# A change to a kernel

A Trainium2 kernel in raw Bass. Each change is traced through the code before it is run; then its result is given, and at the end why.

## The inputs

The reference program's inputs, by name, type and shape:

~~~text
x: float32 [1, 128, 128]
ctx_1024: float32 [1, 2048, 128]
mask_Bx1x1xS2_if1: int32 [1, 1, 1, 2048]
L0_xattn_w_sim: float32 [384]
L0_xattn_b_sim: float32 [1]
L0_xattn_W_qv: float32 [512, 128]
L0_xattn_b_qv: float32 [128]
L0_attn_Wq: float32 [128, 128]
L0_attn_bq: float32 [128]
L0_attn_Wk: float32 [128, 128]
L0_attn_bk: float32 [128]
L0_attn_Wv: float32 [128, 128]
L0_attn_bv: float32 [128]
L0_attn_Wo: float32 [128, 128]
L0_attn_bo: float32 [128]
L0_ffn_q_w: float32 [128, 128]
L0_ffn_q_b: float32 [128]
L0_ffn_k_w: float32 [128, 64]
L0_ffn_k_b: float32 [64]
L0_ffn_v_w: float32 [128, 64]
L0_ffn_v_b: float32 [64]
L0_ffn_o_w: float32 [128, 128]
L0_ffn_o_b: float32 [128]
L0_ffn_router_w: float32 [128, 8]
L0_ffn_router_b: float32 [8]
L0_ffn_w1: float32 [8, 128, 256]
L0_ffn_b1: float32 [8, 256]
L0_ffn_w2: float32 [8, 256, 128]
L0_ffn_b2: float32 [8, 128]
L1_xattn_Wq: float32 [128, 128]
L1_xattn_bq: float32 [128]
L1_xattn_Wk: float32 [128, 128]
L1_xattn_bk: float32 [128]
L1_xattn_Wv: float32 [128, 128]
L1_xattn_bv: float32 [128]
L1_xattn_Wo: float32 [128, 128]
L1_xattn_bo: float32 [128]
L1_attn_qkv_weight: float32 [384, 128]
L1_attn_proj_weight: float32 [128, 128]
L1_attn_proj_bias: float32 [128]
L1_ffn_q_nw: float32 [255, 128]
L1_ffn_q_nb: float32 [255]
L1_ffn_q_w1: float32 [256, 128, 16]
L1_ffn_q_b1: float32 [256, 16]
L1_ffn_q_w2: float32 [256, 16, 128]
L1_ffn_q_b2: float32 [256, 128]
L1_ffn_k_nw: float32 [255, 128]
L1_ffn_k_nb: float32 [255]
L1_ffn_k_w1: float32 [256, 128, 16]
L1_ffn_k_b1: float32 [256, 16]
L1_ffn_k_w2: float32 [256, 16, 128]
L1_ffn_k_b2: float32 [256, 128]
L1_ffn_v_nw: float32 [255, 128]
L1_ffn_v_nb: float32 [255]
L1_ffn_v_w1: float32 [256, 128, 16]
L1_ffn_v_b1: float32 [256, 16]
L1_ffn_v_w2: float32 [256, 16, 128]
L1_ffn_v_b2: float32 [256, 128]
L1_ffn_f_nw: float32 [255, 128]
L1_ffn_f_nb: float32 [255]
L1_ffn_f_w1: float32 [256, 128, 16]
L1_ffn_f_b1: float32 [256, 16]
L1_ffn_f_w2: float32 [256, 16, 128]
L1_ffn_f_b2: float32 [256, 128]
L2_xattn_W_q: float32 [128, 128]
L2_xattn_W_k: float32 [128, 128]
L2_xattn_W_v: float32 [128, 128]
L2_xattn_W_o: float32 [128, 128]
L2_xattn_b_o: float32 [128]
L2_attn_Wqkv: float32 [384, 128]
L2_attn_Wout: float32 [128, 128]
L2_attn_Wpos: float32 [16, 4]
L2_attn_coeffs: float32 [4, 101]
L2_ffn_ln1_scale: float32 [128]
L2_ffn_ln1_bias: float32 [128]
L2_ffn_w_qkv: float32 [128, 384]
L2_ffn_b_qkv: float32 [384]
L2_ffn_w_attnproj: float32 [128, 128]
L2_ffn_b_attnproj: float32 [128]
L2_ffn_ln2_scale: float32 [128]
L2_ffn_ln2_bias: float32 [128]
L2_ffn_w_gate: float32 [128, 8]
L2_ffn_b_gate: float32 [8]
L2_ffn_w_fc: float32 [8, 128, 512]
L2_ffn_b_fc: float32 [8, 512]
L2_ffn_w_fcproj: float32 [8, 512, 128]
L2_ffn_b_fcproj: float32 [8, 128]
L3_xattn_w_kv: float32 [128, 2048]
L3_xattn_w_q: float32 [128, 1024]
L3_xattn_w_out1: float32 [1024, 128]
L3_xattn_w_out2: float32 [128, 128]
L3_xattn_gamma: float32 [128]
L3_attn_Wq: float32 [128, 128]
L3_attn_Wk: float32 [128, 128]
L3_attn_Wv: float32 [128, 128]
L3_attn_Wm1: float32 [32, 128]
L3_attn_bm1: float32 [32]
L3_attn_Wm2: float32 [16, 32]
L3_attn_bm2: float32 [16]
L3_attn_Wproj: float32 [128, 128]
L3_attn_Wfc: float32 [512, 128]
L3_attn_Wcp: float32 [128, 512]
L3_ffn_conf_w: float32 [8, 128]
L3_ffn_conf_b: float32 [8]
L3_ffn_gate_w: float32 [8, 512, 128]
L3_ffn_up_w: float32 [8, 512, 128]
L3_ffn_down_w: float32 [8, 128, 512]
L3_ffn_wealth: float32 [8]
~~~

## The kernel

This version passes the check below. Parts that the changes do not touch are left out, as marked.

~~~python
from contextlib import ExitStack
import numpy as np
import concourse.bass as bass
from concourse import mybir
F32 = mybir.dt.float32
BF16 = mybir.dt.bfloat16
F32R = mybir.dt.float32r
I32 = mybir.dt.int32
ALU = mybir.AluOpType
ACT = mybir.ActivationFunctionType
AX = mybir.AxisListType
P = 128
CTX = 2048
KT_N = CTX // P
BANK = 512
NB = CTX // BANK
H = 16
E = 8
LEAVES = 256
NODES = LEAVES - 1
DEPTH = 8
LW = 16
LEAF1 = LW * P + LW
LEAF = LEAF1 + LW * P + P
WARM = 30
EPS = 1e-5
HIDDEN = -2.0 ** 99
PAIRS = H // 2
PW = 18
VW = PAIRS * PW
QUADS = H // 4
# ... lines 32 to 38 stand in the diff
         ("hm4", H), ("bm8", P), ("bm4", P), ("before", E * E), ("gather", 15 * 16),
         ("flip", P), ("hm32", 4), ("hm32m", 4), ("strip", 2 * P - 8),
# ... lines 41 to 45 left out
ROWS = [("b_sim", 1), ("w1", P), ("l0x_b", P), ("l0a_bq", P), ("l0a_bk", P), ("l0a_bv", P), ("l0a_bo", P),
# ... lines 47 to 66 left out
class Steps:
    def __init__(self, sem):
        self.sem, self.order, self.value, self.taken = sem, [], {}, 0
    def plan(self, *names):
        for n in names:
            assert n not in self.value, n
            self.order.append(n)
            self.value[n] = len(self.order)
    def at(self, name):
        return self.value[name]
    def now(self, name):
        assert self.order[self.taken] == name, (self.order[self.taken], name)
        self.taken += 1
        return 1
def build(nc, dram, out, scratch):
    ctx = ExitStack()
    with ctx:
        def sb(name, shape, dt=F32):
            return ctx.enter_context(nc.sbuf_tensor(name, shape, dt))
        def sem(name):
            return ctx.enter_context(nc.semaphore(name))
        ps = ctx.enter_context(nc.psum_tensor("banks", [P, 8, BANK], F32))
        tiles = {n: sb("p_" + n, [P, width(PACKS[n])]) for n in ("first", "const", "cols", "w_a")}
        rows_t = sb("p_rows", [P, width(ROWS)])
        REG = 8192
        region_at = -(-nc.sbuf_base // 32) * 32
# ... lines 93 to 98 stand in the diff
        probsT_at = -(-nc.sbuf_base // 32) * 32
        probsT = sb("probsT", [P, 4, BANK])
# ... lines 101 to 114 left out
        one = sb("one", [P, P])
# ... lines 116 to 143 left out
        at = {}
        for n, pack in (*((n, PACKS[n]) for n in tiles), ("rows", ROWS)):
            base = rows_t if n == "rows" else tiles[n]
            o = 0
            for name, w in pack:
                at[name if n != "w_a" else "w_" + name] = base[:, o:o + w]
                o += w
        def inside(base, pack):
            o = base
            for name, w in PACKS[pack]:
# ... lines 154 to 160 stand in the diff
        inside(0, "w_l2f")
        inside(inside(w_b_at, "w_b"), "w_c")
        inside(0, "w_l3f")
        inside(2 * REG, "w_l3d")
# ... lines 165 to 168 left out
        keys_r = {"l1x": over("keys_l1x", [P, 4, CTX], region_at + 4 * REG),
                  "l2x": over("keys_l2x", [P, 4, CTX], region_at + 8 * REG)}
        query_r = over("query_r", [P, CTX], sbq_at)
        query_lo = over("query_lo", [P, CTX], region_at + 8 * REG)
        ctx_hi = over("ctx_hi", [P, CTX], region_at + 8 * REG + 4 * CTX)
        ctx_lo = over("ctx_lo", [P, CTX], region_at + 8 * REG + 8 * CTX)
        rows_hi = over("rows_hi", [P, CTX], probsT_at)
        rows_lo = over("rows_lo", [P, CTX], values_at)
        weights_hi = over("weights_hi", [P, KT_N, 2, P], region_at)
        weights_lo = over("weights_lo", [P, KT_N, 2, P], region_at + 4 * 2 * CTX)
        w_vo = region[:, 2 * REG + 3 * CTX:3 * REG]
        b2rows = sbq[:, 8 * P:]
        ident = at["ident"]
        T, V, A, G = (Steps(sem(n)) for n in ("tensor_steps", "vector_steps", "scalar_steps", "gpsimd_steps"))
        PS, PU, PV, PX = (Steps(sem(n)) for n in ("peak_scores", "turned_scores", "weighed_units", "turned_shifts"))
        VM, VL, VQ, VO = (Steps(sem(n)) for n in ("peaks_found", "quad_peaks", "shifts_placed", "quads_taken"))
# ... lines 185 to 191 stand in the diff
        load_n = {}
        stored = sem("stored")
# ... lines 194 to 207 left out
        parts = {"pe": [], "dve": [], "act": [], "pool": [], "sp": []}
# ... lines 209 to 213 left out
        def mm(o, lhsT, rhs, start=True, stop=True):
            return nc.tensor.matmul(o, lhsT, rhs, start=start, stop=stop)
        def tr(o, i, n=P):
            return nc.tensor.transpose(o, i, ident[0:n, 0:n])
        def bc(ap, axis, shape):
# ... lines 219 to 230 stand in the diff
                    for g in range(4):
                        row = 32 * g + 8 * part
                        load(f"keys_{tag}{t}", keys_r[tag][row:row + 8, t, :].bitcast(F32).rearrange("p (a b) -> p a b", a=2),
                             src[32 * t + 8 * g:32 * t + 8 * g + 8, :].rearrange("p (a b) -> p a b", a=2))
        def load(name, dst, src):
            load_n[name] = load_n.get(name, 0) + 16
            nc.sync.dma_start(dst, src).then_inc(loads[name], 16)
        def loaded(eng, name):
            count = 12 if name.startswith("keys_") else {"node": 2, "rows_l1x": 4, "rows_l2x": 4}.get(name, 1)
            eng.wait_ge(loads[name], 16 * count)
        @on("sp")
        def _(sp):
            load("x", xs[:, 0, :], dram["x"])
            load("first", tiles["first"][:, :], dram["first"])
            load("mask", keysT[96:97, :].bitcast(I32), dram["mask"])
            load("cols", tiles["cols"][:, :], dram["cols"])
            load("ctxT", ctxT[:, :], dram["ctxT"])
            load("rows", rows_t[:, :], dram["rows"].partition_broadcast(P))
            load("ctx", values, dram["ctx"])
            load("w_a", tiles["w_a"][:, :], dram["w_a"])
            load("const", tiles["const"][:, :], dram["const"])
            sp.wait_ge(V.sem, V.at("mask.row"))
            sp.wait_ge(A.sem, A.at(("shown", 3)))
            for g in range(4):
                load("rows_l1x", keys_r["l1x"][32 * g + 24:32 * g + 25, :, :].bitcast(F32),
# ... lines 256 to 272 stand in the diff
            sp.wait_ge(V.sem, V.at("l1f.x"))
            hankel = bass.AP(scratch.tensor, 0, [[1, P], [255, H], [1, P]])
            load("bias", biases.rearrange("p (h t) -> p h t", h=H), hankel)
            sp.wait_ge(V.sem, V.at("l2x.o"))
            load("ctx2", values[:, :, 0:P], dram["ctx"])
            load("l2f_b2", b2rows, dram["l2f_b2"].partition_broadcast(P))
            sp.wait_ge(T.sem, T.at(("l3x", "pv", H // 2 - 1, 3)))
            load("w_l3f", region[:, 0:REG], dram["w_l3f"])
            sp.wait_ge(T.sem, T.at(("l3x", "w", H - 1)))
            load("w_l3d", region[:, 2 * REG:2 * REG + width(W_L3D)], dram["w_l3d"])
        def keep(n, bank):
            for _ in range(n):
                mm(ps[:, bank, 0:P], identb[:, :], identb[:, :])
# ... lines 286 to 288 left out
        def norm_vector(dve, tag, src, eps=EPS):
# ... lines 290 to 292 left out
            dve.wait_ge(G.sem, G.at(tag + ".rstd"))
            nc.vector.tensor_scalar(xn[:, :], src, mv[:, 0:1], mv[:, 3:4], ALU.subtract,
                                    ALU.mult).then_inc(V.sem, V.now(tag + ".xn"))
        def norm_gpsimd(pool, tag):
            pool.wait_ge(V.sem, V.at(tag + ".var"))
            nc.gpsimd.tensor_tensor(mv[:, 3:4], mv[:, 2:3], half[:, 0:1], ALU.pow).then_inc(G.sem, G.now(tag + ".rstd"))
# ... lines 299 to 301 left out
        def turn_tensor(pe, tag, src, ready, bank=7, n=P):
            pe.wait_ge(V.sem, V.at(ready))
            tr(ps[0:n, bank, 0:P], src, P).then_inc(T.sem, T.now(tag + ".turned"))
        def turn_vector(dve, tag, dst, bank=7, n=P):
            dve.wait_ge(T.sem, T.at(tag + ".turned"))
            nc.vector.tensor_copy(dst[0:n, :], ps[0:n, bank, 0:P]).then_inc(V.sem, V.now(tag + ".T"))
# ... lines 308 to 353 left out
        def ctx_tensor(pe, tag, nh, score, weigh_tile, last=None):
            def scores(h, *quarters):
                if h == nh:
                    return
                for b in quarters:
                    n = NB * h + b - RING
                    if n >= 0:
                        pe.wait_ge(A.sem, A.at((tag, "x", n // NB, n % NB)))
# ... lines 362 to 393 left out
        def evacuate(eng, tag, g, c):
# ... lines 395 to 397 left out
            if c < SCALAR_TURNS:
                nc.scalar.copy(probsT[:, c, :], ps[:, 5 + c % 2, :]).then_inc(A.sem, A.now((tag, "e", g, c)))
# ... lines 400 to 429 left out
        def sums_vector(dve, tag, nh, dst):
            dve.wait_ge(A.sem, A.at((tag, "x", nh - 1, NB - 1)))
# ... lines 432 to 443 left out
        def heads_tensor(pe, tag, base, q, k, wv):
            for bank, o in ((4, q), (5, k)):
                for t in range(4):
                    m = mm(ps[:, bank, t * P:(t + 1) * P], base[:, o + 8 * t:o + 8 * t + P], xnT[:, :])
                m.then_inc(T.sem, T.now(tag + (".q" if bank == 4 else ".k")))
            mm(ps[:, 6, 0:P], xnT[:, :], wv).then_inc(T.sem, T.now(tag + ".v"))
        def biases_tensor(bank):
            for i in range(4):
                rows = 64 if i < 2 else P
                m = mm(ps[:, bank, 4 * i:4 * i + 4], (pick4 if i < 2 else pick8)[0:rows, :], own_bias[0:rows, i, :])
            m.then_inc(T.sem, T.now("biases"))
        def self_tensor(pe, tag, first=None):
# ... lines 456 to 488 left out
        def self_vector(dve, tag, scale):
            for g in range(4):
# ... lines 491 to 498 left out
                nc.vector.tensor_tensor(probs[:, 1, g * BANK:(g + 1) * BANK].rearrange("p (h t) -> p h t", h=4), s,
                                        bc(nmax[:, 4 * g:4 * g + 4], 2, [P, 4, P]),
                                        ALU.subtract).then_inc(V.sem, V.now((tag, "sub", g)))
# ... lines 502 to 505 left out
            nc.vector.tensor_copy(probs[:, 1, 0:BANK], U).then_inc(V.sem, V.now(tag + ".gathered"))
# ... lines 507 to 509 left out
        def self_scalar(act, tag, scale):
# ... lines 511 to 521 left out
            for g in (1, 3):
                act.wait_ge(T.sem, T.at((tag, "t", g)))
                nc.scalar.copy(probsT[:, g, :], ps[:, 4 + g % 2, :]).then_inc(A.sem, A.now((tag, "e", g)))
        def queries_scalar(act, tag, which, scale=1.0):
            act.wait_ge(T.sem, T.at(tag + ".q"))
            if which is None:
                nc.scalar.activation(probs[:, 0, 0:BANK], ps[:, 4, :], ACT.Copy, scale=scale).then_inc(
# ... lines 529 to 541 left out
            vl(dve, nc.vector.tensor_tensor(small2[:, :], small2[:, :], at["before"], ALU.mult))
# ... lines 543 to 555 left out
        def moe_tensor(pe, tag, w_in, w_gate, w_out, xT, per, midway=None):
# ... lines 557 to 607 left out
        def _(pool):
# ... lines 609 to 613 left out
            nc.gpsimd.memset(vaug[:, 0:H * 9], 1.0).then_inc(G.sem, G.now("const"))
# ... lines 615 to 618 left out
        def hidden_vector(dve, g):
            z = shared[96:97, :]
            vl(dve, nc.vector.tensor_reduce(seen[96:97, 0:1], z, AX.X, ALU.min))
            nc.vector.tensor_scalar(seen[96:97, 1:2], seen[96:97, 0:1], -1.0, 1.0, ALU.mult,
                                    ALU.add).then_inc(V.sem, V.now("mask.any"))
            dve.wait_ge(V.sem, V.at("mask.any"))
            nc.vector.tensor_scalar(keysT[96:97, :], z, seen[96:97, 1:2], HIDDEN, ALU.mult,
                                    ALU.mult).then_inc(V.sem, V.now("mask.row"))
            loaded(dve, "rows")
            nc.vector.tensor_tensor(xb[:, :], xs[:, x_at["l0x"], :], at["l0x_b"], ALU.add)
            vl(dve, nc.vector.tensor_tensor_reduce(tC[:, :], xn[:, :], at["w1"], 1.0, 0.0, ALU.mult, ALU.add,
                                                   small4[:, 0:1]))
# ... lines 631 to 646 left out
        def l0x():
# ... lines 648 to 669 left out
            def _(pe):
                oneb = one[:, :].bitcast(BF16)[:, 0:P]
                pe.wait_ge(G.sem, G.at("const"))
# ... lines 673 to 689 left out
                mm(ps[:, 0, 128:129], tC[0:1, :], one[0:1, 0:1]).then_inc(T.sem, T.now("l0x.batt"))
# ... lines 691 to 701 left out
            def _(dve):
                loaded(dve, "x")
                dve.wait_ge(G.sem, G.at("const"))
# ... lines 705 to 712 left out
                nc.vector.tensor_tensor(s[:, 2:3], s[:, 1:2], nmax[:, 0:1],
                                        ALU.subtract).then_inc(V.sem, V.now("l0x.t"))
# ... lines 715 to 737 left out
            def _(act):
                act.wait_ge(G.sem, G.at("const"))
                for t in range(4):
                    nc.scalar.copy(keys_r["l1x"][:, t, :].rearrange("p (a b) -> p a b", b=P),
                                   bc(one[:, :], 1, [P, KT_N, P])).then_inc(A.sem, A.now(("shown", t)))
# ... lines 743 to 747 left out
            def _(pool):
# ... lines 749 to 752 left out
                nc.gpsimd.tensor_copy(causalb[:, :], at["causal"]).then_inc(G.sem, G.now("prelude"))
# ... lines 754 to 774 left out
                nc.gpsimd.memset(values_t[:, 0:KT_N * VW].rearrange("p (u w) -> p u w", w=PW)[:, :, 16:18],
                                 1.0).then_inc(G.sem, G.now("pairs"))
# ... lines 777 to 797 left out
                m.then_inc(G.sem, G.now("wide"))
# ... lines 799 to 804 left out
        def l0a():
# ... lines 806 to 821 left out
            def _(pe):
                for b in (0, 1):
                    keys_tensor(pe, "l1x", at["w_l1x_k"], b, 2 + b)
# ... lines 825 to 832 left out
                mm(ps[:, 5, 300:301], one[96:97, :], seen[96:97, 1:2]).then_inc(T.sem, T.now("mask.any"))
                distance_tensor(pe, 3)
                pe.wait_ge(V.sem, V.at(("l1x", "low", 0)))
                keys_tensor(pe, "l1x", at["w_l1x_k"], 2, 2)
# ... lines 837 to 839 left out
                pe.wait_ge(V.sem, V.at(("l1x", "low", 1)))
                keys_tensor(pe, "l1x", at["w_l1x_k"], 3, 3)
# ... lines 842 to 845 left out
            def rotate(dve, src, bias, dst, name):
# ... lines 847 to 853 left out
                nc.vector.tensor_tensor(dst[:, :], dst[:, :], tF[:, :], ALU.add).then_inc(V.sem, V.now(name))
                dve.wait_ge(V.sem, V.at(name))
            @on("dve")
            def _(dve):
# ... lines 858 to 865 left out
                dve.wait_ge(T.sem, T.at("mask.any"))
                nc.vector.tensor_copy(bias_rows[:, :], ps[0:4, 5, 320:320 + P])
                vl(dve, nc.vector.tensor_copy(seen[:, 2:3], ps[:, 5, 300:301]))
                dve.wait_ge(G.sem, G.at("pairs"))
                nc.vector.tensor_scalar(part_sign[:, 0, :], part_sign[:, 1, :], seen[:, 2:3], None,
                                        ALU.mult).then_inc(V.sem, V.now("mask"))
# ... lines 872 to 894 left out
        def l0f():
# ... lines 896 to 913 left out
            def _(pe):
                pe.wait_ge(G.sem, G.at("wide"))
                biases_tensor(5)
                pe.wait_ge(G.sem, G.at("prelude"))
# ... lines 918 to 931 left out
            def _(dve):
# ... lines 933 to 939 left out
                nc.vector.tensor_tensor(kT4, ps[:, 5, :].rearrange("p (t n) -> p t n", n=P),
                                        bc(spread_bias[:, 1, :], 2, [P, 4, P]), ALU.add).then_inc(V.sem, V.now("l0f.k"))
# ... lines 942 to 983 left out
        def mix_vector(dve, tag, comb, base, biases=True):
# ... lines 985 to 990 left out
            for e in range(E):
                last = e == E - 1
                dst = xs[:, 1 - x_at[tag], :] if last else (tE, tF)[e % 2][:, :]
# ... lines 994 to 1000 left out
        def keys_tensor(pe, tag, wk, b, bank):
            mm(ps[:, bank, :], wk, ctxT[:, b * BANK:(b + 1) * BANK]).then_inc(T.sem, T.now((tag, "kp", b)))
        def keys_scalar(act, tag, bias, b, bank, high):
            act.wait_ge(T.sem, T.at((tag, "kp", b)))
            o = high[:, b * BANK:(b + 1) * BANK].bitcast(F32R)
            if bias is None:
                m = nc.scalar.copy(o, ps[:, bank, :])
            else:
                m = nc.scalar.activation(o, ps[:, bank, :], ACT.Identity, bias=bias)
            m.then_inc(A.sem, A.now((tag, "k", b)))
        def keys_vector(dve, tag, bias, b, bank, high):
            dve.wait_ge(A.sem, A.at((tag, "k", b)))
            c = slice(b * BANK, (b + 1) * BANK)
            if bias is None:
                m = nc.vector.tensor_tensor(keysT[:, c], ps[:, bank, :], high[:, c], ALU.subtract)
            else:
                m = nc.vector.scalar_tensor_tensor(keysT[:, c], ps[:, bank, :], bias, high[:, c], ALU.add, ALU.subtract)
            m.then_inc(V.sem, V.now((tag, "low", b)))
        def values_plan(tag):
            T.plan(*((tag, "vp", b) for b in range(4)))
            A.plan(*((tag, "v", b) for b in range(4)))
        def values_tensor(pe, tag, wv, banks, after):
            for b in range(4):
                if after[b] is not None:
                    pe.wait_ge(V.sem, V.at((tag, "low", after[b])))
                for j in range(4):
# ... lines 1027 to 1038 stand in the diff
            if q >= 2:
                pool.wait_ge(PX.sem, PX.at((tag, q - 2)))
            of = shifts[:, s, :].rearrange("p (g c) -> p g c", c=32)
            gl(pool, nc.gpsimd.tensor_copy(of[:, :, 25].bitcast(F32R), lows[:, s, :]))
            nc.gpsimd.tensor_tensor(of[:, :, 26], lows[:, s, :], of[:, :, 25],
                                    ALU.subtract).then_inc(GX.sem, GX.now((tag, q)))
        def cross(tag, before, w, scale, masked, q_bias, v_bias, o_bias, pack):
            start_plan(tag)
            for i in range(2):
                T.plan((tag + ".q", i))
# ... lines 1049 to 1055 stand in the diff
                steps.plan(*((tag, q) for q in range(QUADS)))
            for steps in (PU, AP_):
# ... lines 1058 to 1063 left out
            keys = keys_r[tag]
            packed = query_r[:, 0:BANK]
            thirds = (slice(0, P), slice(P, 4 * P))
            sign = part_sign[:, 0 if masked else 1, :]
# ... lines 1068 to 1077 left out
            def _(pe):
# ... lines 1079 to 1128 left out
                def weigh(w, half):
# ... lines 1130 to 1133 left out
                    of = probs[:, w % 2, :].rearrange("p (g j n) -> p g j n", g=4, j=4)
                    for j in (2 * half, 2 * half + 1):
                        t = 4 * c + j
                        for i in range(2):
                            r = 32 * (2 * (t % 2) + i)
                            v = t * VW + (2 * q + i) * PW
                            m = mm(ps[r:r + 32, 7, 0:2 * P].rearrange("p (h n) -> p h n", h=2), values_t[:, v:v + 32],
                                   of[:, 2 * i:2 * i + 2, j, :], t < 2, t >= KT_N - 2)
                    m.then_inc(PV.sem, PV.now((tag, w, half)))
                def fold(q):
                    pe.wait_ge(VO.sem, VO.at((tag, q)))
# ... lines 1145 to 1166 stand in the diff
                turn(0)
                peak(9)
# ... lines 1169 to 1238 left out
            def _(act):
                for i in range(2):
                    act.wait_ge(T.sem, T.at((tag + ".q", i)))
                    nc.scalar.activation(packed[:, thirds[i]], product(i), ACT.Identity, scale=sign[:, 1:2],
# ... lines 1243 to 1249 stand in the diff
                        act.wait_ge(PV.sem, PV.at((tag, u // 4 - 2, 1)))
                    nc.scalar.activation(probs[:, u % 8 // 4, u % 4 * BANK:(u % 4 + 1) * BANK], ps[:, 4 + u % 3, :], ACT.Exp,
                                         scale=scale).then_inc(AP_.sem, AP_.now((tag, u)))
            @on("pool")
# ... lines 1254 to 1261 stand in the diff
            T.plan("l1a.qkv")
            V.plan("l1a.qkv")
# ... lines 1264 to 1271 left out
            def _(pe):
                keep(16, 6)
# ... lines 1274 to 1283 left out
                mm(ps[:, 4, 0:P], tB[:, :], one[:, :]).then_inc(T.sem, T.now("l1a.kv"))
# ... lines 1285 to 1294 left out
            def _(dve):
                dve.wait_ge(V.sem, V.at("l1x.x"))
# ... lines 1297 to 1314 left out
        def tree_plan(n, func=False):
# ... lines 1316 to 1321 left out
            A.plan(("p", n, 2), ("p", n, 3))
# ... lines 1323 to 1345 stand in the diff
                        m = mm(o, ident, w, c == j == 0, j == 4)
            m.then_inc(T.sem, T.now(("o", n)))
# ... lines 1348 to 1354 stand in the diff
            vl(dve, m)
            m = nc.vector.tensor_tensor(h, h, w1[:, LW * P:LEAF1], ALU.add)
# ... lines 1357 to 1363 left out
            loaded(dve, "leaf2_" + n)
            for c in range(2):
                w = second(n, c).rearrange("p (j n) -> p j n", n=P)
                nc.vector.tensor_tensor(w, w, bc(h[:, 4 * c:4 * c + 4], 2, [P, 4, P]), ALU.mult).then_inc(
# ... lines 1368 to 1382 left out
        def walk_vector(dve, first, count, name, place=0):
# ... lines 1384 to 1392 left out
            for d in range(1, DEPTH):
                w = 2 ** d
                dst = paths[:, 0:count, :] if d == DEPTH - 1 else \
# ... lines 1396 to 1403 left out
            for j in range(count):
                m = nc.vector.tensor_tensor_reduce(paths[:, j, :], paths[:, j, :], at["leaf"], 1.0, 0.0, ALU.mult,
                                                   ALU.add, leaf_at[:, first + j:first + j + 1])
            vl(dve, m)
            nc.vector.tensor_copy(leaf_no[:, first:first + count], leaf_at[:, first:first + count]).then_inc(
# ... lines 1409 to 1411 left out
        def l1f():
# ... lines 1413 to 1415 left out
            G.plan("l1f.sd")
            V.plan("l1f.xx")
            G.plan("l1f.xx")
# ... lines 1419 to 1428 stand in the diff
            T.plan("l1f.s")
# ... lines 1430 to 1433 left out
            T.plan("l1f.av")
# ... lines 1435 to 1441 stand in the diff
            s = small4
            @on("pe")
            def _(pe):
                pe.wait_ge(G.sem, G.at("prelude"))
                keep(24, 1)
                turn_tensor(pe, "l1f.xh", tA[:, :], "l1f.xh")
                pe.wait_ge(V.sem, V.at("l1f.xh.T"))
                loaded(pe, "node")
# ... lines 1450 to 1460 stand in the diff
                pe.wait_ge(V.sem, V.at("l1f.qkv"))
# ... lines 1462 to 1464 left out
                mm(ps[:, 1, 0:P], tG[:, :], tE[:, :]).then_inc(T.sem, T.now("l1f.av"))
# ... lines 1466 to 1471 stand in the diff
                dve.wait_ge(V.sem, V.at("l1a.x"))
# ... lines 1473 to 1478 left out
                dve.wait_ge(G.sem, G.at("l1f.sd"))
                nc.vector.tensor_scalar(mv[:, 2:3], mv[:, 3:4], 1e-5, None, ALU.add).then_inc(V.sem, V.now("l1f.xx"))
                dve.wait_ge(G.sem, G.at("l1f.xx"))
                nc.vector.tensor_scalar(tA[:, :], xn[:, :], mv[:, 0:1], mv[:, 3:4], ALU.subtract,
                                        ALU.mult).then_inc(V.sem, V.now("l1f.xh"))
                turn_vector(dve, "l1f.xh", xnT)
                loaded(dve, "node")
                dve.wait_ge(T.sem, T.at("l1f.nodes"))
# ... lines 1487 to 1494 stand in the diff
                nc.vector.tensor_copy(tC[:, :], ps[:, 4, 0:P])
# ... lines 1496 to 1511 left out
                tree_vector(dve, "f", tB[:, :], True)
# ... lines 1513 to 1526 stand in the diff
                tree_scalar(act, "f", ACT.Gelu)
            @on("pool")
            def _(pool):
                norm_gpsimd(pool, "l1f")
                pool.wait_ge(V.sem, V.at("l1f.sd"))
                nc.gpsimd.tensor_tensor(mv[:, 3:4], mv[:, 2:3], half[:, 1:2], ALU.pow).then_inc(G.sem, G.now("l1f.sd"))
                pool.wait_ge(V.sem, V.at("l1f.xx"))
                nc.gpsimd.tensor_tensor(mv[:, 3:4], mv[:, 2:3], half[:, 0:1], ALU.pow).then_inc(G.sem, G.now("l1f.xx"))
                pool.wait_ge(V.sem, V.at("l1f.pathq"))
                tree_gather(pool, "q")
                pool.wait_ge(V.sem, V.at("l1f.paths"))
                tree_gather(pool, "k")
                tree_gather(pool, "v")
# ... lines 1540 to 1545 stand in the diff
            T.plan("l2a.q", "l2a.k", "l2a.v")
            V.plan("l2a.k", "l2a.v")
            A.plan("l2a.q")
            G.plan("l3x.split")
# ... lines 1550 to 1553 left out
            def _(pe):
                loaded(pe, "bias")
                def bias(g):
                    mm(ps[:, g, :], at["flip"], biases[:, g * BANK:(g + 1) * BANK], True, False)
# ... lines 1558 to 1567 left out
                mm(ps[:, 7, 0:P], tB[:, :], at["w_b.l2a_o"]).then_inc(T.sem, T.now("l2a.y"))
            @on("dve")
            def _(dve):
                dve.wait_ge(V.sem, V.at("l2x.x"))
# ... lines 1572 to 1585 left out
            def _(pool):
                norm_gpsimd(pool, tag)
                gl(pool, nc.gpsimd.tensor_copy(ctx_hi[:, :], ctxT[:, :]))
                nc.gpsimd.tensor_tensor(ctx_lo[:, :], ctxT[:, :], ctx_hi[:, :].bitcast(F32),
                                        ALU.subtract).then_inc(G.sem, G.now("l3x.split"))
        def l2f():
# ... lines 1592 to 1619 left out
            def _(pe):
                pe.wait_ge(G.sem, G.at("prelude"))
# ... lines 1622 to 1639 left out
                mm(ps[:, 7, 0:P], tB[:, :], at["w_b.l2f_p"]).then_inc(T.sem, T.now("l2f.ap"))
# ... lines 1641 to 1645 left out
                mm(ps[:, 7, 0:E], xnT[:, :], at["w_b.l2f_g"]).then_inc(T.sem, T.now("l2f.route"))
                loaded(pe, "w_l2f")
                def rank(pe):
                    pe.wait_ge(V.sem, V.at("l2f.mask"))
# ... lines 1650 to 1656 left out
            def affine(dve, ready, name, dst, scale, bias):
                dve.wait_ge(V.sem, V.at(ready))
                vl(dve, nc.vector.tensor_tensor(dst[:, :], xn[:, :], scale, ALU.mult))
                nc.vector.tensor_tensor(dst[:, :], dst[:, :], bias, ALU.add).then_inc(V.sem, V.now(name))
            @on("dve")
            def _(dve):
# ... lines 1663 to 1671 left out
                nc.vector.tensor_tensor(kT4, ps[:, 5, :].rearrange("p (t n) -> p t n", n=P),
                                        bc(spread_bias[:, 3, :], 2, [P, 4, P]), ALU.add).then_inc(V.sem, V.now("l2f.k"))
# ... lines 1674 to 1688 left out
                nc.vector.tensor_tensor(s[:, 32:40], s[:, 16:24], s[:, 24:32], ALU.mult).then_inc(V.sem, V.now("l2f.mask"))
# ... lines 1690 to 1713 left out
            def _(pool):
# ... lines 1715 to 1719 left out
                nc.gpsimd.tensor_tensor(rows_lo[:, :], values_t[:, 0:CTX], rows_hi[:, :].bitcast(F32),
                                        ALU.subtract).then_inc(G.sem, G.now("l3x.rows"))
        def l3x():
# ... lines 1723 to 1798 left out
            def _(pe):
# ... lines 1800 to 1811 left out
                pe.wait_ge(G.sem, G.at("l3x.split"))
# ... lines 1813 to 1858 left out
                pe.wait_ge(G.sem, G.at("l3x.rows"))
# ... lines 1860 to 1878 left out
                mm(ps[:, 5, 0:P], tB[:, :], at["w_b.l3x_o2"]).then_inc(T.sem, T.now("l3x.2"))
            @on("dve")
            def _(dve):
# ... lines 1882 to 1884 left out
                for n in range(2):
                    nc.vector.tensor_copy(qheads[:, n * BANK:(n + 1) * BANK], ps[:, 6 + n, :]).then_inc(
# ... lines 1887 to 1895 left out
                def low(g, c):
                    dve.wait_ge(A.sem, A.at((tag, "e", g, c)))
                    nc.vector.tensor_tensor(sides(g, c, weights_lo), ps[:, 4 + c % 2, :].rearrange("p (a b) -> p a b", a=4),
                                            sides(g, c, weights_hi).bitcast(F32), ALU.subtract).then_inc(
# ... lines 1900 to 1973 left out
            def _(pool):
# ... lines 1975 to 1982 left out
                m.then_inc(G.sem, G.now("l3a.wide"))
                norm_gpsimd(pool, "l3xo")
        def l3a():
# ... lines 1986 to 2013 left out
            def _(pe):
# ... lines 2015 to 2018 left out
                pe.wait_ge(G.sem, G.at("l3a.wide"))
# ... lines 2020 to 2030 left out
                pe.wait_ge(G.sem, G.at("l3a.sel"))
# ... lines 2032 to 2056 left out
            def _(dve):
# ... lines 2058 to 2088 left out
                dve.wait_ge(G.sem, G.at("l3a.rs"))
# ... lines 2090 to 2098 left out
            def _(act):
# ... lines 2100 to 2104 left out
                nc.scalar.copy(kx, ps[:, 0:2, :].rearrange("p a b -> p (a b)")).then_inc(A.sem, A.now("l3a.k"))
                nc.scalar.copy(qx, ps[:, 4:6, :].rearrange("p a b -> p (a b)")).then_inc(A.sem, A.now("l3a.q"))
            @on("pool")
            def _(pool):
                norm_gpsimd(pool, tag)
                nc.gpsimd.tensor_copy(probsT[0:H, 0:2, :].rearrange("p a (h n) -> p (a h) n", n=64),
                                      bc(ident[0:H, 0:H], 2, [H, H, 64])).then_inc(G.sem, G.now("l3a.sel"))
                pool.wait_ge(V.sem, V.at("l3a.ss"))
                nc.gpsimd.tensor_tensor(mv[:, 3:4], mv[:, 2:3], half[:, 0:1], ALU.pow).then_inc(G.sem, G.now("l3a.rs"))
# ... lines 2114 to 2168 left out
        wide_high = probsT[:, :, :].rearrange("p a b -> p (a b)")
        tmp18 = sb("halves", [P, 36])
        paths = sbq[:, 0:3 * LEAVES].rearrange("p (n k) -> p n k", n=3)
# ... lines 2172 to 2197 left out
        def _(sp):
            sp.wait_ge(V.sem, V.at("l3f.x"))
            nc.sync.dma_start(out, xs[:, 1 - x_at["l3f"], :]).then_inc(stored, 16)
            sp.wait_ge(stored, 16)
# ... lines 2202 to 2222 left out
def constants():
# ... lines 2224 to 2238 left out
    c["before"] = np.tile((e[None, :] < e[:, None]).reshape(1, E * E), (P, 1))
# ... lines 2240 to 2249 left out
    step = np.clip(np.round(far * f(63)), 0, 63)
# ... lines 2251 to 2257 left out
def packed(inputs):
# ... lines 2259 to 2278 left out
    ctx = a["ctx_1024"].reshape(CTX, P)
# ... lines 2280 to 2287 left out
    rows = [a["L0_xattn_b_sim"], ws[0:P], a["L0_xattn_b_qv"], a["L0_attn_bq"], a["L0_attn_bk"], a["L0_attn_bv"],
# ... lines 2289 to 2322 left out
def kernel(**inputs):
# ... lines 2324 to 2327 left out
    dram = {}
    for n, v in arrays.items():
        dram[n] = nc.dram_tensor("in_" + n, v.shape, mybir.dt.from_np(v.dtype), kind="ExternalInput").ap()
# ... lines 2331 to 2335 left out
~~~

## The check

Each version is built for the chip and then run in the instruction-level simulator with its race detector on. The run must end, and the outputs must be finite and agree with the reference within bounds. A version can fail by a data race, a semaphore race, a deadlock, NaN or inf, wrong values, a read of memory that it has not written, or a refusal by the build. The simulator fills memory that was never written with NaN and refuses most reads of bytes that still belong to an earlier tile.

## Change 1, to the kernel above

~~~diff
--- before.py
+++ after.py
@@ -32,7 +32,8 @@
 UNITS = KT_N
 ROWS_OF = 27
 PEAKS = 8 * QUADS
-VALUE_BANKS = (6, 7, 5, 6)
+VALUE_BANKS = (6, 7, 4, 7)
+KEY_BANKS = (4, 5, 6, 5)
 LEAD = 11
 FIRST = [("ident", P)]
 CONST = [("causal", P), ("cos", P), ("sin", P), ("tri", P), ("iota1", P), ("hm8", H),
@@ -93,6 +94,7 @@
         region = sb("region", [P, 3 * REG])
         ctxT = sb("ctxT", [P, CTX])
         keysT = sb("keysT", [P, CTX])
+        w_k2 = sb("w_k2", [P, P])
         values_at = -(-nc.sbuf_base // 32) * 32
         values_t = sb("values", [P, KT_N * VW + 16])
         probs = sb("probs", [P, 2, CTX])
@@ -154,7 +156,9 @@
                 at[pack + "." + name] = region[:, o:o + w]
                 o += w
             return o
-        leaves = {n: region[:, o:o + LEAF] for n, o in (("q", 0), ("v", LEAF), ("k", 2 * REG), ("f", 0))}
+        spare = probs[:, :, :].rearrange("p a b -> p (a b)")
+        leaves = {n: (region[:, o:o + LEAF1], region[:, o + LEAF1:o + LEAF]) for n, o in (("q", 0), ("v", LEAF), ("f", 0))}
+        leaves["k"] = (spare[:, 0:LEAF1], values_t[:, 0:LEAF - LEAF1])
         w_b_at = 2 * REG - width(W_B) - width(W_C)
         assert w_b_at >= max(2 * LEAF, REG)
         inside(2 * REG, "w_l0f")
@@ -185,7 +189,7 @@
         GX, AP_ = (Steps(sem(n)) for n in ("shifts_split", "units_weighted"))
         v_link, a_link, g_link = sem("vector_link"), sem("scalar_link"), sem("gpsimd_link")
         loads = {n: sem("loaded_" + n) for n in
-                 ("x", "first", "const", "cols", "rows", "w_a", "ctxT", "ctx", "mask", "w_l0f", "l0f_b2", "node",
+                 ("x", "first", "w_k2", "const", "cols", "rows", "w_a", "ctxT", "ctx", "mask", "w_l0f", "l0f_b2", "node",
                   *("leaf1_" + t for t in "qkvf"),
                   *("leaf2_" + t for t in "qkvf"), "w_b", "w_c", "w_l2f", "l2f_b2", "w_l3f", "w_l3d", "ctx2", "bias", "rows_l1x", "rows_l2x",
                   *(f"keys_{c}{t}" for c in ("l1x", "l2x") for t in range(4)))}
@@ -219,12 +223,12 @@
             return ap.unsqueeze(axis).broadcast_to(shape)
         x_at = {n: i % 2 for i, n in enumerate(STAGES)}
         def stack_keys(sp, tag, high):
-            sp.wait_ge(V.sem, V.at((tag, "low", 3)))
+            low = G if tag == "l2x" else V
+            sp.wait_ge(low.sem, low.at((tag, "low", 3)))
             if tag == "l2x":
                 for g in range(4):
                     r = slice(32 * g + 24, 32 * g + ROWS_OF)
-                    load("rows_l2x", keys_r[tag][r, :, :].rearrange("p t (a b) -> p (t a) b", b=P).bitcast(F32),
-                         bc(one[r, :], 1, [ROWS_OF - 24, 4 * KT_N, P]))
+                    load("rows_l2x", keys_r["l2x"][r, :, :].bitcast(F32), keys_r["l1x"][r, :, :].bitcast(F32))
             for t in range(4):
                 for part in range(3):
                     src = high if part < 2 else keysT[:, :]
@@ -256,17 +260,18 @@
                      bc(keysT[96:97, :], 1, [1, 4, CTX]))
             load("w_l0f", region[:, 2 * REG:2 * REG + width(W_L0F)], dram["w_l0f"])
             load("l0f_b2", b2rows, dram["l0f_b2"].partition_broadcast(P))
+            load("w_k2", w_k2[:, :], dram["w_b"][:, 4 * P:5 * P])
             sp.wait_ge(V.sem, V.at("d.3"))
             nc.sync.dma_start(scratch, dists[:, :]).then_inc(bias_out, 16)
             stack_keys(sp, "l1x", shared[:, :])
             loaded(sp, "keys_l1x3")
             load("node", nodew, dram["node"])
             load("node", nbias, dram["nbias"].partition_broadcast(P))
+            stack_keys(sp, "l2x", wide_high)
+            loaded(sp, "rows_l2x")
             sp.wait_ge(V.sem, V.at("l1x.o"))
             load("w_b", region[:, w_b_at:w_b_at + width(W_B)], dram["w_b"])
             load("w_c", region[:, w_b_at + width(W_B):2 * REG], dram["w_c"])
-            sp.wait_ge(T.sem, T.at(("o", "k")))
-            stack_keys(sp, "l2x", wide_high)
             sp.wait_ge(T.sem, T.at(("o", "f")))
             load("w_l2f", region[:, 0:REG], dram["w_l2f"])
             sp.wait_ge(bias_out, 16)
@@ -1027,12 +1032,24 @@
                     t = 4 * b + j
                     m = mm(ps[:, banks[b], j * P:(j + 1) * P], ctxT[:, t * P:(t + 1) * P], wv)
                 m.then_inc(T.sem, T.now((tag, "vp", b)))
+        def value_scalar(act, tag, b, bank):
+            act.wait_ge(T.sem, T.at((tag, "vp", b)))
+            o = values_t[:, 4 * b * VW:4 * (b + 1) * VW].rearrange("p (u w) -> p u w", w=PW)
+            nc.scalar.copy(o[:, :, 0:16], ps[:, bank, :].rearrange("p (u w) -> p u w", w=16)).then_inc(
+                A.sem, A.now((tag, "v", b)))
         def values_scalar(act, tag, banks):
             for b in range(4):
-                act.wait_ge(T.sem, T.at((tag, "vp", b)))
-                o = values_t[:, 4 * b * VW:4 * (b + 1) * VW].rearrange("p (u w) -> p u w", w=PW)
-                nc.scalar.copy(o[:, :, 0:16], ps[:, banks[b], :].rearrange("p (u w) -> p u w", w=16)).then_inc(
-                    A.sem, A.now((tag, "v", b)))
+                value_scalar(act, tag, b, banks[b])
+        def key_scalar(act, b):
+            act.wait_ge(T.sem, T.at(("l2x", "kp", b)))
+            c = slice(b * BANK, (b + 1) * BANK)
+            nc.scalar.copy(wide_high[:, c].bitcast(F32R), ps[:, KEY_BANKS[b], :])
+            nc.scalar.copy(keysT[:, c], ps[:, KEY_BANKS[b], :]).then_inc(A.sem, A.now(("l2x", "k", b)))
+        def low_gpsimd(pool, b):
+            pool.wait_ge(A.sem, A.at(("l2x", "k", b)))
+            c = slice(b * BANK, (b + 1) * BANK)
+            nc.gpsimd.tensor_tensor(keysT[:, c], keysT[:, c], wide_high[:, c], ALU.subtract).then_inc(
+                G.sem, G.now(("l2x", "low", b)))
         def shift_gpsimd(pool, tag, q):
             s = q % 2
             pool.wait_ge(VL.sem, VL.at((tag, q)))
@@ -1049,7 +1066,11 @@
                 A.plan((tag + ".qhi", i))
                 V.plan((tag + ".qs", i))
             if masked:
-                values_plan(tag)
+                T.plan(("l2x", "kp", 0), (tag, "vp", 0), (tag, "vp", 1), ("l2x", "kp", 1), ("l2x", "kp", 2), (tag, "vp", 2),
+                       ("l2x", "kp", 3), (tag, "vp", 3))
+                A.plan(("l2x", "k", 0), (tag, "v", 0), (tag, "v", 1), ("l2x", "k", 1), ("l2x", "k", 2), (tag, "v", 2),
+                       ("l2x", "k", 3), (tag, "v", 3))
+                G.plan(*(("l2x", "low", b) for b in range(NB)))
             PS.plan(*((tag, k) for k in range(PEAKS)))
             VM.plan(*((tag, k) for k in range(PEAKS)))
             for steps in (VL, GX, PX, VQ, VO):
@@ -1145,22 +1166,33 @@
                     mm(ps[:, 0, 0:P], quad_rows[:, 112 - 32 * q:240 - 32 * q], taken_quad(q), q == 0, q == QUADS - 1)
                     return mm(ps[:, 1, 0:P], quad_sums[:, 112 - 32 * q:240 - 32 * q], taken_quad(q), q == 0,
                               q == QUADS - 1)
-                def value(t):
-                    bank = VALUE_BANKS[t // 4]
-                    if t == 8:
+                def value(b):
+                    if b == 2:
+                        pe.wait_ge(A.sem, A.at(("l2x", "k", 0)))
+                    if b == 3:
+                        pe.wait_ge(A.sem, A.at((tag, "v", 1)))
+                    for j in range(4):
+                        t = 4 * b + j
+                        m = mm(ps[:, VALUE_BANKS[b], j * P:(j + 1) * P], ctxT[:, t * P:(t + 1) * P], w("v"))
+                    m.then_inc(T.sem, T.now((tag, "vp", b)))
+                def key(b):
+                    if b == 0:
+                        loaded(pe, "w_k2")
+                    if b == 1:
                         pe.wait_ge(V.sem, V.at((tag + ".qs", 1)))
-                    if t == 12:
+                    if b == 2:
                         pe.wait_ge(A.sem, A.at((tag, "v", 0)))
-                    m = mm(ps[:, bank, t % 4 * P:(t % 4 + 1) * P], ctxT[:, t * P:(t + 1) * P], w("v"))
-                    if t % 4 == 3:
-                        m.then_inc(T.sem, T.now((tag, "vp", t // 4)))
+                    if b == 3:
+                        pe.wait_ge(A.sem, A.at(("l2x", "k", 1)))
+                    keys_tensor(pe, "l2x", w_k2[:, :], b, KEY_BANKS[b])
+                early = {0: (key, 0), 1: (value, 0), 2: (value, 1), 3: (key, 1), 4: (key, 2), 5: (value, 2), 6: (key, 3),
+                         7: (value, 3)}
                 for k in range(9):
                     peak(k)
-                    if masked and k:
-                        value(2 * k - 2)
-                        value(2 * k - 1)
-                        keep(2, 4)
-                    elif k:
+                    if masked and k < 8:
+                        step, b = early[k]
+                        step(b)
+                    elif not masked and k:
                         keep(9, 7)
                 if masked:
                     pe.wait_ge(A.sem, A.at((tag, "v", 3)))
@@ -1243,7 +1275,16 @@
                                          bias=row_mask[:, 0:1] if masked else row_mask[:, 1:2]).then_inc(
                                              A.sem, A.now((tag + ".qhi", i)))
                 if masked:
-                    values_scalar(act, tag, VALUE_BANKS)
+                    for t in range(4):
+                        loaded(act, f"keys_l1x{t}")
+                    key_scalar(act, 0)
+                    value_scalar(act, tag, 0, VALUE_BANKS[0])
+                    value_scalar(act, tag, 1, VALUE_BANKS[1])
+                    key_scalar(act, 1)
+                    key_scalar(act, 2)
+                    value_scalar(act, tag, 2, VALUE_BANKS[2])
+                    key_scalar(act, 3)
+                    value_scalar(act, tag, 3, VALUE_BANKS[3])
                 for u in range(last):
                     act.wait_ge(PU.sem, PU.at((tag, u)))
                     if u >= 8:
@@ -1254,8 +1295,14 @@
             def _(pool):
                 norm_gpsimd(pool, tag)
                 gl(pool, nc.gpsimd.memset(shifts[:, :, :], 0.0))
+                if masked:
+                    low_gpsimd(pool, 0)
+                    low_gpsimd(pool, 1)
                 for q in range(QUADS):
                     shift_gpsimd(pool, tag, q)
+                    if masked and q == 0:
+                        low_gpsimd(pool, 2)
+                        low_gpsimd(pool, 3)
         def l1a():
             tag = "l1a"
             start_plan(tag)
@@ -1323,23 +1370,23 @@
             T.plan(("o", n))
         def tree_gather(pool, n):
             i = TREES.index(n)
-            for layer, dst in ((1, leaves[n][:, 0:LEAF1]), (2, leaves[n][:, LEAF1:LEAF])):
+            for layer, dst in zip((1, 2), leaves[n]):
                 nc.gpsimd.indirect_dma_start(dst, None, dram[f"tree{layer}_{n}"], bass.IndirectOffsetOnAxis(
                     leaf_no[:, i:i + 1], 0)).then_inc(loads[f"leaf{layer}_{n}"], 16)
         def units(n):
             i = TREES.index(n)
             return small3[:, LW * i:LW * (i + 1)]
         def second(n, c):
-            return leaves[n][:, LEAF1 + 4 * c * P:LEAF1 + 4 * (c + 1) * P]
+            return leaves[n][1][:, 4 * c * P:4 * (c + 1) * P]
         def tree_tensor(pe, n, turned):
             o = ps[:, 4 + TREES.index(n), 0:P]
             loaded(pe, "leaf1_" + n)
-            keep(44 if n == "f" else WARM, 0)
+            keep({"q": WARM, "f": 44}.get(n, 0), 0)
             for c in range(4):
                 made = A if c >= 2 else V
                 pe.wait_ge(made.sem, made.at(("p", n, c)))
                 for j in range(5 if c == 3 else 4):
-                    w = second(n, c)[:, j * P:(j + 1) * P] if j < 4 else leaves[n][:, LEAF - P:LEAF]
+                    w = second(n, c)[:, j * P:(j + 1) * P] if j < 4 else leaves[n][1][:, LW * P:]
                     if turned:
                         m = mm(o, w, ident, c == j == 0, j == 4)
                     else:
@@ -1348,7 +1395,7 @@
         def tree_vector(dve, n, x, func=False):
             loaded(dve, "leaf1_" + n)
             h = units(n)
-            w1 = leaves[n]
+            w1 = leaves[n][0]
             for j in range(LW):
                 w = w1[:, j * P:(j + 1) * P]
                 m = nc.vector.tensor_tensor_reduce(w, x, w, 1.0, 0.0, ALU.mult, ALU.add, h[:, j:j + 1])
@@ -1419,10 +1466,7 @@
             V.plan("l1f.xh")
             turn_plan("l1f.xh")
             T.plan("l1f.nodes")
-            T.plan(*(("l2x", "kp", b) for b in range(NB)))
-            A.plan(*(("l2x", "k", b) for b in range(NB)))
-            values_plan("l2x")
-            V.plan("l1f.pathq", "l1f.paths", *(("l2x", "low", b) for b in range(NB)))
+            V.plan("l1f.pathq", "l1f.paths")
             for n in "qkv":
                 tree_plan(n)
             V.plan("l1f.qkv")
@@ -1435,7 +1479,9 @@
             V.plan("l1f.y")
             turn_plan("l1f.y")
             T.plan("l1f.nodef")
+            values_plan("l2x")
             V.plan("l1f.pathf")
+            G.plan("l2x.ones")
             A.plan("l2x.wq")
             tree_plan("f", True)
             V.plan("l1f.x")
@@ -1450,11 +1496,6 @@
                 for j in range(3):
                     m = mm(logits(j), xnT[:, :], nodew[:, j * NODES:(j + 1) * NODES])
                 m.then_inc(T.sem, T.now("l1f.nodes"))
-                loaded(pe, "w_b")
-                for b in range(NB):
-                    keys_tensor(pe, "l2x", at["w_b.l2x_k"], b, 3 + b)
-                values_tensor(pe, "l2x", at["w_b.l2x_v"], (7, 3, 4, 5), (None, 0, 1, 2))
-                pe.wait_ge(A.sem, A.at(("l2x", "v", 3)))
                 tree_tensor(pe, "q", True)
                 tree_tensor(pe, "k", True)
                 tree_tensor(pe, "v", False)
@@ -1466,6 +1507,8 @@
                 turn_tensor(pe, "l1f.y", tB[:, :], "l1f.y", 7)
                 pe.wait_ge(V.sem, V.at("l1f.y.T"))
                 mm(logits(0), xnT[:, :], nodew[:, 3 * NODES:4 * NODES]).then_inc(T.sem, T.now("l1f.nodef"))
+                loaded(pe, "w_b")
+                values_tensor(pe, "l2x", at["w_b.l2x_v"], (2, 3, 4, 5), (None,) * 4)
                 tree_tensor(pe, "f", False)
             @on("dve")
             def _(dve):
@@ -1487,8 +1530,6 @@
                 walk_vector(dve, 0, 1, "l1f.pathq")
                 dve.wait_ge(V.sem, V.at("l1f.pathq"))
                 walk_vector(dve, 1, 2, "l1f.paths", 1)
-                for b in range(NB):
-                    keys_vector(dve, "l2x", None, b, 3 + b, wide_high)
                 for n in "qkv":
                     tree_vector(dve, n, tA[:, :])
                 dve.wait_ge(T.sem, T.at(("o", "v")))
@@ -1513,14 +1554,12 @@
                 end_vector(dve, tag, ps[:, 7, 0:P], xb[:, :], ("o", "f"))
             @on("act")
             def _(act):
-                for b in range(NB):
-                    keys_scalar(act, "l2x", None, b, 3 + b, wide_high)
-                values_scalar(act, "l2x", (7, 3, 4, 5))
                 for n in "qkv":
                     tree_scalar(act, n)
                 act.wait_ge(V.sem, V.at("l1f.m"))
                 nc.scalar.activation(tF[:, :], ps[:, 0, 0:P], ACT.Exp, bias=s[:, 1:2], scale=float(1.0 / np.sqrt(P)),
                                      accum_out=s[:, 2:3]).then_inc(A.sem, A.now("l1f.p"))
+                values_scalar(act, "l2x", (2, 3, 4, 5))
                 loaded(act, "w_b")
                 act.wait_ge(T.sem, T.at(("l1x.q", 1)))
                 regroup(at["w_b.l2x_q"], "l2x.wq")
@@ -1540,6 +1579,9 @@
                 pool.wait_ge(V.sem, V.at("l1f.pathf"))
                 pool.wait_ge(T.sem, T.at(("o", "q")))
                 tree_gather(pool, "f")
+                pool.wait_ge(T.sem, T.at(("o", "k")))
+                nc.gpsimd.memset(values_t[:, 0:KT_N * VW].rearrange("p (u w) -> p u w", w=PW)[:, :, 16:18],
+                                 1.0).then_inc(G.sem, G.now("l2x.ones"))
         def l2a():
             tag = "l2a"
             start_plan(tag)
~~~

### Trace

1. The hunks, in order.
 - VALUE_BANKS becomes (6,7,4,7); KEY_BANKS (4,5,6,5) is new.
 - `w_k2` is a new [128,128] fp32 tile, 512 bytes per partition.
 - Leaf "k" moves from `region` at 2*REG to `probs` plus `values_t`; leaves become pairs.
 - A `w_k2` load semaphore and DMA are added.
 - `stack_keys` for l2x waits on G and fills `rows_l2x` from `keys_r["l1x"]`; its call moves ahead of the `w_b` load, with `loaded(sp, "rows_l2x")` after it.
 - `value_scalar`, `key_scalar`, `low_gpsimd` are new.
 - The l1x cross plans and issues the l2x keys in its peak loop on PE, ACT and Pool.
 - Tree helpers index the pairs; warm-up counts change.
 - l1f drops the key work, moves the l2x values after `l1f.nodef`, and adds the memset `l2x.ones`.

2. Do plans and issue orders agree? For k = 0..7, `early` issues key0, value0, value1, key1, key2, value2, key3, value3. `T.plan` lists kp0, vp0, vp1, kp1, kp2, vp2, kp3, vp3; ACT's plan and calls have the same order. Pool gives low0, low1, then low2 and low3 after shift 0, as `G.plan` lists. In l1f, T has nodef, vp0..3, then tree f, and the PE does the same. ACT issues values, `l2x.wq`, tree f, as planned. Counts agree.

3. PSUM banks in the peak loop.
 - key0 uses bank 4. The old loop already wrote bank 4 from k=1 through `keep(2, 4)`, without an added wait.
 - value0 uses 6 and value1 uses 7. key1 uses 5 after `V.at((tag + ".qs", 1))`, the wait the old code held for bank 5.
 - key2 reuses 6 after A v0; value2 reuses 4 after A k0; key3 reuses 5 after A k1; value3 reuses 7 after A v1.
 - The later turned scores (banks 4 to 6) and weighing (bank 7) follow `pe.wait_ge(A.sem, A.at((tag, "v", 3)))`, the last of these A values. Each reuse has its wait.

4. Key operands. `key_scalar` copies PSUM to `wide_high` and then to `keysT`, and only the second copy increments. The Trainium skill describes the ScalarE queue as strict FIFO. Pool then subtracts SBUF operands only, so its lack of PSUM access does not bite. Are old readers of `keysT` finished? ACT runs `loaded(act, f"keys_l1x{t}")` for t=0..3, each waiting 16*12 = 192, so all 48 stacking DMAs have landed before the overwrite. Closed.

5. `w_k2` is written by its DMA and read by key0 after `loaded(pe, "w_k2")`. The column range `4 * P:5 * P` depends on W_B's order, which is left out. Growth is 512 bytes, and the total cannot be formed from the printed lines.

6. Leaf k. LEAF1 = 16*128+16 = 2064 and LEAF = 2064+2048+128 = 4240. The first part fits probs' 4096 columns; the second is 2176 columns of `values_t`, whose width is 16*144+16 = 2320. Its last slice starts at LW*P = 2048 and runs 128 columns. Are l2x values written over live leaf data? ACT issues `values_scalar` after `act.wait_ge(V.sem, V.at("l1f.m"))`, and DVE passes `T.at(("o", "v"))` after tree k. Pool's ones wait for `T.at(("o", "k"))` and fill columns 16:18 of each unit, while ACT fills 0:16. The ones' G count precedes the l2x norm's count, so l2x receives them through that chain. Closed.

7. Could SP hang? `stack_keys(sp, "l2x", wide_high)` needs G low3, hence A k3, T kp3 and shift 0. Those need the l1x key loads, node-independent work and `w_k2`, all issued earlier on SP. `w_b` follows and is first needed in l1f or later on the printed lines. No cycle appears.

8. Row fill. The source is now `keys_r["l1x"]`, rows 32g+24 to 32g+26, [3,4,2048] on both sides, four DMAs for 64. Row 24 holds the mask instead of ones; l2x selects `row_mask[:, 1:2]`, whose values are left out. Rows 25 and 26 come from the `shown` copies. Destination `region[:, 2*REG:3*REG]` no longer holds leaf k, and `w_l0f` was consumed before kp3 on the in-order PE.

9. Who overwrites that new source? `keys_l1x` starts at `region_at + 4 * REG` bytes, element 8192 of region. Leaf "v" runs from 4240 to 2*4240 = 8480. Its second part, 6304..8480, therefore covers 8192..8479: the first 288 columns of t=0 of `keys_l1x`, on all 128 partitions, rows 24 to 26 of each group included. `w_b` starts at or past 8480 and is held by `loaded(sp, "rows_l2x")`; leaf v is not.

10. Does some other wait hold the leaf-v gather back? Pool waits `V.at("l1f.paths")`, then runs `tree_gather(pool, "v")`. That V step comes from the walks, DVE's `T.at("l1f.nodes")` and `loaded(pe, "node")`. SP issues `node` before `stack_keys(sp, "l2x", ...)`, so its arrival says nothing of `rows_l2x`. G low3 permits the row DMAs to start but does not say they finished reading. Only SP is printed waiting on `rows_l2x`. It then issues `w_b`; the PE's `loaded(pe, "w_b")` now stands after `l1f.nodef`, and ACT's stands after `l1f.p`, both later than the gather.

11. Does DMA order close it? The row copies go out on SP and the gather on Pool. The Trainium skill says nothing orders DMAs across the 16 engines, and that the author's ordering is the completion semaphore. The row read and the gather write are therefore unordered on the printed lines. A wait on `w_b` inside the omitted l1a lines would close it through SP; none is shown.

12. Forecast. Plans, banks and the new leaf-k home hold. The first fault expected is the read of `keys_r["l1x"]` by `rows_l2x` against the leaf-v gather on columns 8192..8479, reported as a data race. In simulated time the read probably ends long before, so values would likely survive. The left-out l1a waits and mask column leave some doubt.

Verdict before the run: it fails with a data race (chance of passing: 38 in 100).

### Result

The version failed with a data race.

~~~text
RaceCondition: Single-core race (core 0)
WRITE(region) without proper synchronization with prior op READ(keys_l1x_49) that updates loaded_rows_l2x to 16, but this WRITE only waited on loaded_rows_l2x >= 0. Both are SDMA packets (numbered per (queue, engine) ring, over the whole run, in the order their producers registered them): prior is packets on HWDGE queue of SP (qSPDynamicHW) engines 0,1,2 (#67 on engine 0); current is packets on SWDGE queue 0 (qPoolDynamic) engines 0,1,2,3,4,5,6,7,8,9,10,11,12,13,14,15 (#5 on engine 0): different DMA queues, and nothing but a waited semaphore orders packets across queues. Remedy: wait the earli [cut]
Prior Instruction I-6527 :  SP DMACopy wait:S[gpsimd_steps]>=12 out=[dt.float32@keys_l2x_50_set+196608:[[8192, 3], [1, 8192]]] in=[dt.float32@keys_l1x_49_set+196608:[[8192, 3], [1, 8192]]] queue=qSPDynamicHW mode=Copy oob_is_err=True cce_op=AluOpType.bypass single_packet=False ant_dge_precooked=False  update:S[loaded_rows_l2x]+=16
Current Instruction I-6374 :  PL DMACopy out=[dt.float32@region_set+6304:[[24576, 128], [1, 2176]]] in=[dt.float32@in_tree2_v_set:[[2176, 256], [1, 2176]], dt.uint32@leaf_no_set+2:[[4, 128], [1, 1]], R[Pool_last_index_6372]] queue=qPoolDynamic mode=Copy oob_is_err=True cce_op=AluOpType.bypass single_packet=False ant_dge_precooked=False  update:S[loaded_leaf2_v]+=16
~~~

## Trying a fix

Steps 9 to 11 found this. The READ of keys_l1x_49 is I-6527, the first `rows_l2x` copy; the WRITE is I-6374, the leaf-v gather at region 6304, which waited `loaded_rows_l2x >= 0`. Pool must wait for all four copies, count 64, before that gather.

~~~diff
--- before.py
+++ after.py
@@ -1576,4 +1576,5 @@
                 pool.wait_ge(V.sem, V.at("l1f.paths"))
                 tree_gather(pool, "k")
+                loaded(pool, "rows_l2x")
                 tree_gather(pool, "v")
                 pool.wait_ge(V.sem, V.at("l1f.pathf"))
~~~

`loaded` gives 16*4 = 64, so every row copy has landed, and thus finished reading, before either leaf-v gather. The q and k gathers do not touch elements from 8192 on and need no such wait. SP issues the copies after G low3, which precedes this wait on Pool, so no cycle arises. No step count or space changes. The main risk is a hidden second fault: another reader of a moved buffer, the `w_k2` columns or the mask row. Chance of passing: 77 in 100.

The patched version passed the check.

The pass confirms that waiting for count 64 orders the row copies before the leaf-v gather, as the cause says; the patched version was not run on a chip. It cures the fault and keeps the change. It gives up the overlap of the row copies with leaf v's first layer, columns 4240 to 6303, which shares no byte with them. The wait could stand between the two layers inside `tree_gather`.

## Why change 1 failed

The deciding rule is in the Trainium skill's DMA page: nothing but a waited completion semaphore orders DMAs on different queues. The event that lets a copy start says nothing of when it has finished reading. Before the change the rows came from `one`, so this read of the region did not exist. A chip has the same hazard: a late copy would put tree weights into l2x's rows. How often the timing allows it is not run.

The trace in hindsight. The forecast of the trace was right. Steps 9 to 11 decided it, and they hold: 8480 - 8192 = 288 shared columns, and no wait on `rows_l2x` ahead of the leaf-v gather. The wait in left-out lines that step 11 allowed for did not exist.

The patched version's pass removes, as far as the check reaches, step 8's doubt about the mask row copied in place of ones and step 5's about the `w_k2` column range and space, and it agrees with the bank order of step 3. Step 8's claim about `w_l0f` and step 6's chain from the ones to the l2x norm rested partly on left-out lines. Step 12's remark that the read probably ends long before is a guess, not run.

To carry over. When a copy is re-sourced from a buffer that was previously dead, find every later tile laid over those bytes and check that each writer waits, itself or through a step of another engine, for the copy's completion, not merely for the event that lets the copy start. A DMA write later in the same ring, that is the same queue of the same DMA engine, comes after the copy's read without such a wait; being on the same queue is not enough where the packets run on different engines.
